# AdaLN block: chunked gated linear recurrence plus gated feed-forward network

A Trainium2 kernel in Tile, and a series of changes to it. Each change is traced through the code, then its result is given.

The kernel applies modulated norms, a recurrence over chunks of 64 tokens with a triangular inverse per chunk, and a feed-forward network to pairs of chunks. During setup, weights arrive as 22 `parts` in `st` tiles (twelve slots): `look` copies each part's low 16-bit halves into a `low` tile on `act`, and `counted()` sums those on `pe` into `bad`. Parts 0 to 5 go to `fw1`, `fw2` and `fw3` by copies on `dve`; `keep` writes parts 6 to 11 into `fhs[0]`, one of the DRAM tiles `fhs`, which `Ffn.stream` reads later. Each `stage()` ties every engine's new instructions behind the last one traced on that engine, while data dependences and tile slots order work across engines.

## The inputs

The reference program's inputs, by name, type and shape:

~~~text
L0_attn_out: float32 [4, 2048, 256]
L0_attn_Ww: float32 [256, 256]
L0_attn_Wr: float32 [256, 256]
L0_attn_decay: float32 [4]
L0_attn_log_alpha: float32 [4]
L0_ffn_w1_w: float32 [1024, 256]
L0_ffn_w1_s: float32 [1024]
L0_ffn_w2_w: float32 [1024, 256]
L0_ffn_w2_s: float32 [1024]
L0_ffn_h1_w: float32 [1024, 1024]
L0_ffn_h1_s: float32 [1024]
L0_ffn_h2_w: float32 [1024, 1024]
L0_ffn_h2_s: float32 [1024]
L0_ffn_w3_w: float32 [256, 1024]
L0_ffn_w3_s: float32 [256]
L0_c: float32 [4, 256]
L0_wmod: float32 [256, 1536]
~~~

## The kernel

This version passes the check below. Parts that the changes do not touch are left out, as marked.

~~~python
from contextlib import ExitStack, contextmanager
import numpy as np
import concourse.bass as bass
import concourse.tile as tile
from concourse import mybir
from concourse._compat import with_exitstack
F32 = mybir.dt.float32
FR = mybir.dt.float32r
BF = mybir.dt.bfloat16
U16 = mybir.dt.uint16
I32 = mybir.dt.int32
AF = mybir.ActivationFunctionType
ALU = mybir.AluOpType
AX = mybir.AxisListType
PSUM = bass.MemoryType.PSUM
DRAM = bass.MemoryType.DRAM
P = 128
C = 64
K = 32
IDENT = 0
KEPT = 128
DIFF, STRICT, PROW, TAIL = (KEPT + n for n in (0, 64, 128, 192))
NCONST = KEPT + 193
def constants():
    i = np.arange(P)
    t = (i % C)[:, None]
    col = np.arange(C)[None, :]
    out = np.zeros((P, NCONST), np.float32)
    out[:, IDENT:IDENT + P] = np.eye(P)
    out[:, DIFF:DIFF + C] = np.maximum(col - t, 0)
    out[:, STRICT:STRICT + C] = col > t
    out[:, PROW:PROW + C] = np.arange(C)
    out[:, TAIL] = C - 1 - i % C
    return out
def over(ap, dim, n):
    shape = list(ap.shape)
    shape.insert(dim, n)
    return ap.unsqueeze(dim).to_broadcast(shape)
class Engine:
    def __init__(self, eng):
        self.eng, self.last = eng, None
    def __getattr__(self, name):
        make = getattr(self.eng, name)
        def call(*args, **kwargs):
            made = make(*args, **kwargs)
            self.last = made.ins
            return made
        return call
@with_exitstack
def adaln_block_kernel(ctx: ExitStack, tc: tile.TileContext, x_in, ww, wr, decay, log_alpha, w1, w2, h1, h2, w3, scol,
                       s3, c_t, wmod, consts, out):
    nc = tc.nc
    B, T, D = x_in.shape
    H = decay.shape[0]
    HID = w1.shape[1]
    NK, NH = D // P, HID // P
    NS = T // C
    NP = NS // 2
    N = 2 * B * C
    EPS = 1e-5
    pe, dve, act, pool, sp = (Engine(e) for e in (nc.tensor, nc.vector, nc.scalar, nc.gpsimd, nc.sync))
    engines = (pe, dve, act, pool, sp)
    @contextmanager
    def stage():
        with ExitStack() as stack:
            for e in engines:
                if e.last is not None:
                    stack.enter_context(tc.issue_after(e.last))
            yield
    cp = ctx.enter_context(tc.tile_pool(name="const", bufs=1))
    ps2 = ctx.enter_context(tc.tile_pool(name="ps2", bufs=2, space=PSUM))
    ps1 = ctx.enter_context(tc.tile_pool(name="ps1", bufs=1, space=PSUM))
    pf = ctx.enter_context(tc.tile_pool(name="pf", bufs=3, space=PSUM))
    dp = ctx.enter_context(tc.tile_pool(name="dram", bufs=1, space=DRAM))
    kept = cp.tile([P, KEPT], F32, name="kept")
    ident = kept[:, IDENT:IDENT + P]
    wwT = cp.tile([P, NK, D], F32, name="wwT")
    wrT = cp.tile([P, 2, NK, D], F32, name="wrT")
    sc = cp.tile([P, 4, NH], F32, name="sc")
    LT = cp.tile([P, 4, C], F32, name="LT")
    NLT = cp.tile([P, 4, C], F32, name="NLT")
    gpT = cp.tile([P, 2, C], F32, name="gpT")
    gtail = cp.tile([P, H], F32, name="gtail")
    gC = cp.tile([P, 2], F32, name="gC")
    mod = cp.tile([P, 6, 2, D], F32, name="mod")
    half = cp.tile([P, 8], F32, name="half")
    SA, CA, GA, SB, CB, GB = range(6)
    fw1 = cp.tile([P, NK, HID], FR, name="fw1")
    fw2 = cp.tile([P, NK, HID], FR, name="fw2")
    fw3 = cp.tile([P, NH, D], FR, name="fw3")
    flag = cp.tile([1, 1], I32, name="flag")
    ys = [cp.tile([P, 2, D], F32, name=f"y{n}") for n in range(6)]
    rks = [cp.tile([P, 2, D], F32, name=f"rk{n}") for n in range(2)]
    keys = [cp.tile([P, 2, 2, 2, C + 1], F32, name=f"keys{n}") for n in range(2)]
    vs = [cp.tile([P, 2, D], F32, name=f"v{n}") for n in range(2)]
    rkgs = [cp.tile([P, 2, 2, 2, C], F32, name=f"rkg{n}") for n in range(2)]
    xn0 = rkgs[0].rearrange("q p n b t -> q (p n b t)").rearrange("q (n d) -> q n d", n=2)
    wkgs = [cp.tile([P, 2, D], F32, name=f"wkg{n}") for n in range(2)]
    hid = cp.tile([P, 2, D], F32, name="hid")
    IT = cp.tile([P, 2, 8, C], F32, name="IT")
    E = cp.tile([P, 2, 8, C], F32, name="E")
    S = cp.tile([P, 2, 4, C], F32, name="S")
    U = cp.tile([P, K, K], F32, name="U")
    Z = cp.tile([P, 16, K], F32, name="Z")
    Dm = cp.tile([P, 2, 8, K], F32, name="Dm")
    firsts = xn0, Dm.rearrange("q s u i -> q (s u i)").rearrange("q (n d) -> q n d", n=2)
    d1 = dp.tile([4, 2, 8, K, K], F32, name="d1")
    d2 = dp.tile([K, 4, 2, 8, K], F32, name="d2")
    fhs = [dp.tile([NH, P, NH, P], F32, name=f"fh{n}") for n in range(2)]
    dve.memset(half, -0.5)
    pool.memset(keys[0], 0.0)
    pool.memset(S, 0.0)
    pool.memset(wkgs[0], 0.0)
    ap = ctx.enter_context(tc.tile_pool(name="att", bufs=1))
    st = ctx.enter_context(tc.tile_pool(name="stats", bufs=2))
    def move(out, in_):
        sp.dma_start(out=out, in_=in_)
    def heads(t):
        return t.rearrange("q n (a d) -> q (n a) d", d=C)
    def load(s):
        for b in range(2):
            move(out=ys[s % 6][C * b:C * b + C], in_=x_in[b::2, s * C:(s + 1) * C, :].rearrange("q t d -> t q d"))
    def moments(s, tag="bs"):
        x = ys[s % 6]
        mv = st.tile([P, 2, 2], F32, tag="mv" + tag, name="mv", bufs=2)
        for n in range(2):
            bs = st.tile([P, 6], F32, tag="bs", name="bs")
            dve.bn_stats(bs, x[:, n, :])
            dve.bn_aggr(mv[:, n, :], bs)
        rs = st.tile([P, 2], F32, tag="rs" + tag, name="rs", bufs=2)
        dve.tensor_scalar(rs, mv[:, :, 1], EPS, None, ALU.add)
        pool.tensor_tensor(rs, rs, half[:, 0:2], ALU.pow)
        return mv, rs
    def modulated(to, s, got, shift, scale):
        x, (mv, rs) = ys[s % 6], got
        for n in range(2):
            dve.scalar_tensor_tensor(to[:, n, :], x[:, n, :], mv[:, n, 0:1], mod[:, scale, n, :], ALU.subtract, ALU.mult)
        for n in range(2):
            dve.scalar_tensor_tensor(to[:, n, :], to[:, n, :], rs[:, n:n + 1], mod[:, shift, n, :], ALU.mult, ALU.add)
    def local_hidden(s, hid, got):
        modulated(hid, s, got, SA, CA)
    def local_squares(hid):
        sq = ap.tile([P, 2, D], F32, tag="xn", name="sq")
        act.activation(sq, hid, AF.Square)
        return sq
    def local_sizes(sq):
        rn = st.tile([P, 8], F32, tag="rn", name="rn")
        dve.tensor_reduce(rn, heads(sq), AX.X, ALU.add)
        dve.tensor_scalar(rn, rn, 1e-24, None, ALU.max)
        pool.tensor_tensor(rn, rn, half, ALU.pow)
        return rn
    def local_units(s, hid, rn):
        pool.tensor_tensor(heads(rks[s % 2]), heads(hid), over(rn, 2, C), ALU.mult)
    def local_residual(s, hid):
        x = ys[s % 6]
        t = ap.tile([P, 2, D], F32, tag="tmp", name="gh")
        pool.tensor_tensor(t, hid, mod[:, GA], ALU.mult)
        pool.tensor_tensor(x, x, t, ALU.add)
    def local_keys(s, hid):
        key, rk = keys[s % 2], rks[s % 2]
        tp = ps2.tile([P, 2, 2, 2, P], F32, tag="a2", name="tp")
# ... lines 162 to 166 left out
        if s > 0:
            act.copy(k4[:, :, 0:1], old[:, :, C:C + 1])
        act.copy(k4[:, :, 1:C + 1], tp[:, 1].rearrange("q p n (b t) -> q (p n b) t", t=C))
        hT = ap.tile([P, 2, 2, P], F32, tag="hT", name="hT")
        act.copy(hT[:, :, 0, :], tp[:, 0, :, 0, :])
        act.copy(hT[:, :, 1, :].rearrange("q p (b t) -> q p b t", t=C)[:, :, ::-1, :],
                 tp[:, 0, :, 1, :].rearrange("q p (b t) -> q p b t", t=C))
        return hT
    def local_reads(s):
        pool.tensor_tensor(rkgs[s % 2].rearrange("q p n b t -> q p (n b) t"),
                           keys[s % 2].rearrange("q p n b t -> q p (n b) t")[:, :, :, 1:C + 1], over(gpT, 2, 4), ALU.mult)
    def local_shift(s):
        rk, wkg = rks[s % 2], wkgs[s % 2]
        for b in range(2):
            if s > 0:
                move(out=wkg[C * b:C * b + 1], in_=rks[1 - s % 2][C * b + C - 1:C * b + C])
            move(out=wkg[C * b + 1:C * b + C], in_=rk[C * b:C * b + C - 1])
    def local_writes(s):
        w4 = wkgs[s % 2].rearrange("q n (a d) -> q n a d", d=C)
        pool.tensor_tensor(w4, w4, over(over(gtail, 1, 2), 3, C), ALU.mult)
    def local_values(s, hT):
        vp = ps1.tile([P, 2, D], F32, tag="a1", name="vp")
        for n in range(2):
            for k in range(NK):
                pe.matmul(vp[:, n, :], lhsT=hT[:, k, n, :], rhs=wwT[:, k, :], start=k == 0, stop=k == NK - 1)
        act.copy(vs[s % 2], vp)
    def local_grams(s, now=True):
        i, key = s % 2, keys[s % 2]
        G = ps2.tile([P, 2, 2, 256], F32, tag="a2", name="G")
# ... lines 196 to 203 left out
        def mask(m):
            to, at_, by = ((E, 0, NLT), (IT, 1, LT))[m]
            dve.tensor_tensor(to[:, i].rearrange("q (a n) t -> q a n t", n=2), g4[:, :, :, at_:at_ + C], over(by, 2, 2),
                              ALU.mult)
        if now:
            mask(0)
            mask(1)
        return mask
    def local_begin():
# ... lines 213 to 217 left out
        for g in range(2):
            move(out=U[C * g:C * g + C], in_=d1.rearrange("x s u j i -> (x s u) j i"))
        pool.memset(Z, 0.0)
        diag = Z.rearrange("q c i -> q (c i)")
        for g in range(2):
            pool.memset(diag[C * g:C * g + C, g::K + 2], 1.0)
    def local_inverse(j):
        n, w = j // 2 + 1, K - 1 - j
        t = ap.tile([P, 16, K], F32, tag="zt", name="zt")
        dve.tensor_tensor(t[:, 0:n, 0:w], Z[:, 0:n, j:j + 1].to_broadcast([P, n, w]), over(U[:, j, j + 1:K], 1, n),
                          ALU.mult)
        dve.tensor_tensor(Z[:, 0:n, j + 1:K], Z[:, 0:n, j + 1:K], t[:, 0:n, 0:w], ALU.add)
    def local_blocks():
        dst = d2.rearrange("(c g) x s u i -> g (x s u) c i", g=2)
        for g in range(2):
            move(out=dst[g], in_=Z[C * g:C * g + C])
        E4 = E.rearrange("q s (a n) i -> q (s a) n i", n=2)
        for b in range(2):
            for k in range(2):
                for n in range(2):
                    r = slice(C * (b ^ n) + K * k, C * (b ^ n) + K * k + K)
                    move(out=E4[r, :, n, K * k:K * k + K],
                         in_=d2[:, 2 * b + k].rearrange("j s (a n) i -> j (s a) n i", n=2)[:, :, n, :])
    def local_diagonal():
        E4, D4 = (t.rearrange("q s (a n) i -> q (s a) n i", n=2) for t in (E, Dm))
        dve.transpose(D4[:, :, 0, :], E4[:, :, 0, 0:K])
        for b in range(2):
            dve.transpose(D4[C * b:C * b + K, :, 1, :], E4[C * (1 - b):C * (1 - b) + K, :, 1, 0:K])
    def local_merge1():
        yp = ps2.tile([P, 2, 512], F32, tag="a2", name="yp")
        for i in range(2):
            for u in range(8):
                for b in range(2):
                    a, e, n, m = C * b, C * (b ^ u % 2), u % 2, (4 * i + u // 2) * K
                    pe.matmul(yp[e + K:e + C, n, m:m + K], lhsT=E[a:a + K, i, u, K:C], rhs=Dm[a:a + K, i, u, :],
                              start=True, stop=True)
        Y = ap.tile([P, 2, 8, K], F32, tag="zt", name="Y")
        for b in range(2):
            r = slice(C * b + K, C * b + C)
            act.copy(Y.rearrange("q s (a n) i -> q n (s a) i", n=2)[r],
                     yp[r, :, 0:8 * K].rearrange("q n (a i) -> q n a i", i=K))
        return Y
    def local_merge2(Y):
        ep = ps1.tile([P, 2, 8, K], F32, tag="a1", name="ep")
        for i in range(2):
            for u in range(8):
                for b in range(2):
                    a = C * b
                    pe.matmul(ep[a:a + K, i, u, :], lhsT=Y[a + K:a + C, i, u, :], rhs=E[a + K:a + C, i, u, K:C],
                              start=True, stop=True)
        for b in range(2):
            r = slice(C * b, C * b + K)
            act.copy(E[r, :, :, K:C], ep[r])
    UNITS = [(p, n, h, b) for p in range(2) for n in range(2) for h in range(2) for b in range(2)]
    BY_NH = [(p, n, h, b) for p in range(2) for b in range(2) for n in range(2) for h in range(2)]
    BY_NB = [(p, n, h, b) for p in range(2) for h in range(2) for n in range(2) for b in (1, 0)]
    def at(p, h):
        return slice(P * p + C * h, P * p + C * h + C)
    def rec_state(s):
        key, rkg, v = keys[s % 2], rkgs[s % 2], vs[s % 2]
        R = ps2.tile([P, 2, 512], F32, tag="a2", name="R")
        O = ps2.tile([P, 2, 512], F32, tag="a2", name="O")
# ... lines 280 to 289 left out
        oT = ap.tile([P, 4, 2, C], F32, tag="oT", name="oT", bufs=2)
        act.copy(oT.rearrange("q (p n) b t -> q n p (b t)", n=2), O[:, :, 0:256].rearrange("q n (p c) -> q n p c", p=2))
        return oT
    def rec_values(s):
        v = vs[s % 2]
        V = ps2.tile([P, 2, 512], F32, tag="a2", name="V")
        for p, n, h, b in BY_NB:
            q, e, u = slice(C * b, C * b + C), C * (b ^ n), 4 * h + 2 * p + n
            pe.matmul(V[q, n, at(p, h)], lhsT=E[e:e + C, s % 2, u, :], rhs=v[e:e + C, n, at(p, h)], start=True, stop=True)
        vn = ap.tile([P, 2, D], F32, tag="vn", name="vn")
        act.copy(vn, V[:, :, 0:D])
        return vn
    def rec_update(s, vn, oT):
        wkg = wkgs[s % 2]
        new = ps2.tile([P, 2, 2, 256], F32, tag="a2", name="new")
        OI, SS = new[:, :, 0, :], new[:, :, 1, :]
# ... lines 306 to 312 left out
        for p in range(2):
            m = slice(2 * p, 2 * p + 2)
            dve.scalar_tensor_tensor(S[:, :, m, :].rearrange("q b m e -> q b (m e)"),
                                     S[:, :, m, :].rearrange("q b m e -> q b (m e)"), gC[:, p:p + 1],
                                     SS[:, :, p * P:(p + 1) * P], ALU.mult, ALU.add)
        new4 = OI.rearrange("q b (m t) -> q m b t", t=C)
        if oT is None:
            oT = ap.tile([P, 4, 2, C], F32, tag="oT", name="oT", bufs=2)
# ... lines 321 to 324 left out
    def rec_out(s, oT):
        ap_ = ps1.tile([P, 2, D], F32, tag="a1", name="ap_")
        for n in range(2):
            for p in range(2):
                pe.matmul(ap_[:, n, :], lhsT=oT[:, 2 * p + n].rearrange("q b t -> q (b t)"), rhs=wrT[:, n, p, :],
                          start=p == 0, stop=p == 1)
        return ap_
    def rec_gain(s, ap_, eng=pool):
        y = ys[s % 6]
        t = ap.tile([P, 2, D], F32, tag="ga", name="ga")
        dve.tensor_tensor(t, ap_, mod[:, GA], ALU.mult)
        eng.tensor_tensor(y, y, t, ALU.add)
    def split(to, a, eng=None):
        act.copy(to[0], a)
        (eng or dve).tensor_tensor(to[1], a, to[0].bitcast(F32), ALU.subtract)
    def ffn_norm(s, got, xn=None):
        xn = ap.tile([P, 2, D], F32, tag="xn", name="xn") if xn is None else xn
        modulated(xn, s, got, SB, CB)
        return xn
    def ffn_turn(s, xn, hs, exact):
        tp = ps1.tile([P, NK, 2, P], F32, tag="a1", name="tpf")
        for k in range(NK):
            for n in range(2):
                pe.transpose(tp[:, k, n, :], xn[:, n, k * P:(k + 1) * P], ident)
        half_ = slice(s % 2 * B * C, (s % 2 + 1) * B * C)
        tp = tp.rearrange("q k n t -> q k (n t)")
        if exact:
            split([hs[:, :, 0, half_], hs[:, :, 1, half_]], tp)
        else:
            act.copy(hs[:, :, 0, half_], tp)
    class Ffn:
        GATED, GELU, LAST = 16, 64, 8
        UNITS = GATED + GELU + LAST
        def __init__(self, g, hs, fp, exact):
            self.g, self.a, self.fp, self.exact = g, hs, fp, exact
            self.parts = 2 if exact else 1
            self.next, self.new, self.coming, self.todo, self.lower, self.at = None, [], [], None, [], 0
        def run(self):
            for n, _ in enumerate(self.fractions()):
                while self.lower and self.lower[0][0] <= n:
                    self.lower.pop(0)[1]()
                self.at = n + 1
                yield
        def fractions(self):
            for o in range(NH):
                yield from self.gated(o)
            for layer in range(2):
                for o in range(NH):
                    yield from self.hidden(layer, o)
            yield from self.last()
        def cost(self, n):
            if n < self.GATED:
                got = (0.75, 0.7 if n == self.GATED - 1 else 0) if n % 2 else (0, 1.3)
            elif n < self.GATED + self.GELU:
                got = (0.75 if n % 4 == 1 else 0, 1.8 if n % 4 == 3 else 0)
            else:
                got = (0.75 if n == self.GATED + self.GELU + 1 or n >= self.UNITS - 3 and n % 2 else 0, 0)
            return 0.92, *got
        def boundary(self, n):
            left = -(n + 1 - self.GATED) % 32
            return 0.92 * left if n >= self.GATED - 4 and 0 < left < 4 else None
        def ring(self, k):
            return self.fp.tile([P, k, P], FR if self.exact else F32, tag="w", name="w", bufs=3)
        def fetch(self, src, o):
            t = self.ring(src.shape[0] // P)
            nc.sync.dma_start(out=t, in_=src[:, o:o + P].rearrange("(k p) o -> p k o", p=P))
            return t
        def acts(self, o):
            if o == 0:
                self.next = self.fp.tile([P, NH, self.parts, N], FR if self.exact else F32, tag="act", name="act")
            to = self.next[:, o, 0, :]
            if self.exact:
                to = self.fp.tile([P, N], F32, tag="raw", name="raw", bufs=4)
            return to
        def done(self, o, to, eng=dve, wait=0):
            if self.exact:
                high, low = (self.next[:, o, n, :] for n in range(2))
                act.copy(high, to)
                self.lower.append((self.at + wait, lambda: eng.tensor_tensor(low, to, high.bitcast(F32), ALU.subtract)))
            if o == NH - 1:
                self.a = self.next
        def product(self, ps, w, units):
            count = w.shape[1] * self.parts
            for m in range(count):
                k, i = divmod(m, self.parts)
                pe.matmul(ps, lhsT=w[:, k, :], rhs=self.a[:, k, i, :], start=m == 0, stop=m == count - 1)
                if (m + 1) * units % count == 0 and m < count - 1:
                    yield
        def gated(self, o):
            pair = []
            for w, src in ((fw1, w1), (fw2, w2)):
                ps = pf.tile([P, N], F32, tag="f", name="ps1")
                w = w[:, :, o * P:o * P + P] if self.exact else self.fetch(src, o * P)
                yield from self.product(ps, w, 1)
                pair.append(ps)
                if len(pair) == 1:
                    to = self.acts(o)
                    act.activation(to, ps, AF.Silu, scale=sc[:, 0, o:o + 1])
                    if self.todo:
                        self.done(*self.todo)
                    yield
            dve.scalar_tensor_tensor(to, pair[1], sc[:, 1, o:o + 1], to, ALU.mult, ALU.mult)
            self.todo = o, to, pool
            if o == NH - 1:
                self.done(o, to, wait=2)
# ... lines 430 to 432 left out
        def stream(self, m):
            if self.exact and m < 2 * NH:
                w = self.ring(NH)
                self.coming.append(w)
                act.dma_start(out=w.bitcast(F32), in_=fhs[m // NH][m % NH])
        def hidden(self, layer, o):
            ps = pf.tile([P, N], F32, tag="f", name="ps2")
            w = self.coming.pop(0) if self.exact else self.fetch((h1, h2)[layer], o * P)
            yield from self.product(ps, w, 4)
            to = self.acts(o)
            act.activation(to, ps, AF.Gelu, scale=sc[:, 2 + layer, o:o + 1])
            self.done(o, to, wait=2)
            self.stream(layer * NH + o + 3)
            yield
        def last(self):
            ps = [pf.tile([P, 2, D], F32, tag="f", name="ps3") for i in range(2)]
            most, count = (NH - 1) * self.parts, NH * self.parts
            def some(i, n, ms):
                at_ = slice((2 * i + n) * P, (2 * i + n + 1) * P)
                for d in (0,) if self.exact else range(0, D, P):
                    w = fw3 if self.exact else self.fetch(w3, d)
                    for m in ms if self.exact else range(count):
                        k, j = divmod(m, self.parts)
                        pe.matmul(ps[i][:, n, d:d + w.shape[2]], lhsT=self.a[:, k, j, at_], rhs=w[:, k, :],
                                  start=m == 0, stop=m == count - 1)
            for i in range(2):
                if self.exact:
# ... lines 460 to 462 left out
            for i in range(2):
                some(i, 0, range(most, count))
                some(i, 1, range(count))
                t = ap.tile([P, 2, D], F32, tag="gb", name="gb")
                dve.tensor_tensor(t, ps[i], mod[:, GB], ALU.mult)
                self.new.append((2 * self.g + i, t))
                if self.g == NP - 1:
# ... lines 470 to 472 left out
        def store(self, eng):
            s, t = self.new.pop(0)
            y = ys[s % 6]
            eng.tensor_tensor(y, y, t, ALU.add)
            for b in range(2):
                rows = out[b::2, s * C:(s + 1) * C, :].rearrange("q t d -> t q d")
                move(out=rows, in_=y[C * b:C * b + C])
    with tc.tile_pool(name="setup", bufs=1) as su:
        wmv = wmod.rearrange("(k p) o -> p k o", p=P)
        wm = [su.tile([P, NK, 2 * D], F32, name=f"wm{n}") for n in range(3)]
        act.dma_start(out=wm[0], in_=wmv[:, :, 0:2 * D])
        cT = su.tile([P, NK, B], F32, name="cT")
        move(out=cT, in_=c_t.rearrange("(k p) b -> p k b", p=P))
        dec = su.tile([P, 2, H], F32, name="dec")
        move(out=dec[:, 0, :], in_=decay.partition_broadcast(P))
        load(0)
        load(1)
        sk = su.tile([P, NCONST - KEPT], F32, name="sk")
        move(out=sk, in_=consts[:, KEPT:NCONST])
        move(out=kept, in_=consts[:, 0:KEPT])
        move(out=dec[:, 1, :], in_=log_alpha.partition_broadcast(P))
        load(2)
        move(out=wwT, in_=ww.rearrange("(k p) o -> p k o", p=P))
        parts = [(t, w, k) for t, w in ((fw1, w1), (fw2, w2)) for k in range(NK)]
        parts += [(fw3, w3, k) for k in range(0, NH, 4)] + [(fhs[n], w, k) for n, w in enumerate((h1, h2)) for k in range(NH)]
        staged, seen, known, gone = [], [], [], []
        def fetch(count):
            for n in range(count):
                t = su.tile([P, HID], F32, tag="st", name="st", bufs=12)
                _, w, k = parts[len(staged)]
                staged.append(t)
                k2 = HID // w.shape[1]
                act.dma_start(out=t.rearrange("q (k o) -> q k o", k=k2),
                              in_=w[P * k:P * (k + k2), :].rearrange("(k p) o -> p k o", p=P))
        bad = pf.tile([1, 512], F32, tag="f", name="bad")
        ones = su.tile([P, 1], BF, name="ones")
        def look(count):
            for n in range(len(seen), len(seen) + count):
                with stage():
                    low = su.tile([P, HID], BF, tag="low", name="low", bufs=9)
                    act.copy(low, staged[n].bitcast(U16).rearrange("q (o e) -> q o e", e=2)[:, :, 0])
                seen.append(low)
        def counted():
            while len(known) < len(seen):
                n = len(known)
                known.append(n)
                with stage():
                    for m in range(2):
                        pe.matmul(bad, lhsT=ones, rhs=seen[n][:, 512 * m:512 * m + 512], start=n == 0 and m == 0,
                                  stop=n == len(parts) - 1 and m == 1)
        def keep(count):
            for n in range(count):
                at_ = 6 + len(gone)
                to, w, k = parts[at_]
                gone.append(at_)
                with stage():
                    act.dma_start(out=to[:, :, k, :].rearrange("o p c -> p o c"),
                                  in_=staged[at_].rearrange("q (o c) -> q o c", c=P))
        def part(at_, n):
            return sk[:, at_ - KEPT:at_ - KEPT + n]
        sg = su.tile([P, NK * B + H], F32, name="sg")
        gam = sg[:, NK * B:]
        act.activation(sg[:, 0:NK * B], cT.rearrange("q k b -> q (k b)"), AF.Sigmoid)
        act.activation(gam, dec[:, 0, :], AF.Sigmoid)
        scT = su.tile([P, NK, B], F32, name="scT")
        dve.tensor_tensor(scT.rearrange("q k b -> q (k b)"), cT.rearrange("q k b -> q (k b)"), sg[:, 0:NK * B], ALU.mult)
        scb = su.tile([P, NK, B, C], F32, name="scb")
        dve.tensor_copy(scb, over(scT, 3, C))
        with stage():
            fetch(8)
        lg = su.tile([P, H], F32, name="lg")
        with stage():
            act.activation(lg, gam, AF.Ln)
        def rows(n, k):
            return scb[:, k, 2 * n:2 * n + 2, :].rearrange("q b t -> q (b t)")
        def modulation(j):
            got = []
            for n in range(2):
                ps = pf.tile([P, 2, D], F32, tag="f", name="ps_mod")
                for k in range(NK):
                    pe.matmul(ps, lhsT=rows(n, k), rhs=wm[j][:, k, :], start=k == 0, stop=k == NK - 1)
                got.append(ps)
            return got
        with stage():
            got = [moments(0), moments(1)]
            for n, ps in enumerate(modulation(0)):
                dve.tensor_copy(mod[:, SA, n, :], ps[:, 0, :])
                dve.tensor_scalar(mod[:, CA, n, :], ps[:, 1, :], 1.0, None, ALU.add)
            lgc = su.tile([P, 2], F32, name="lgc")
            for h in range(2):
                r = slice(C * h, C * h + C)
                act.copy(lgc[r, :], lg[r, :].rearrange("q (p h) -> q h p", h=2)[:, h, :])
            for p in range(2):
                for h in range(2):
# ... lines 567 to 572 left out
        hids = [su.tile([P, 2, D], F32, name=f"hid{n}") for n in range(3)] + [hid]
        def begin(s, got):
            local_hidden(s, hids[s], got)
            sq = ap.tile([P, 2, D], F32, tag="xn", name="sq")
            dve.tensor_tensor(sq, hids[s], hids[s], ALU.mult)
            return local_sizes(sq)
        with stage():
            rn = begin(0, got[0])
            local_units(0, hids[0], rn)
        with stage():
            rn = begin(1, got[1])
            local_units(1, hids[1], rn)
            dve.tensor_tensor(LT, LT, over(part(STRICT, C), 1, 4), ALU.mult)
            dve.tensor_scalar(NLT, LT, -1.0, None, ALU.mult)
        with stage():
            hT0 = local_keys(0, hids[0])
        with stage():
            local_values(0, hT0)
        with stage():
            hT1 = local_keys(1, hids[1])
            masks = [local_grams(0, False), local_grams(1, False)]
        with stage():
            masks[0](0)
            masks[1](0)
        with stage():
            local_begin()
            local_shift(0)
            local_shift(1)
            masks[0](1)
            masks[1](1)
            got = moments(2)
        with stage():
            local_values(1, hT1)
        look(6)
        with stage():
            rn = begin(2, got)
        with stage():
            for n in range(6):
                to, w, k = parts[n]
                k2 = HID // w.shape[1]
                dve.tensor_copy(to[:, k:k + k2, :].rearrange("q k o -> q (k o)"), staged[n])
            local_units(2, hids[2], rn)
        with stage():
            first = su.tile([K, K], F32, name="first")
            act.copy(first, U[P - K:P, 0, :])
            fetch(4)
            move(out=wm[1], in_=wmv[:, :, 2 * D:4 * D])
            move(out=wm[2], in_=wmv[:, :, 4 * D:6 * D])
            load(3)
            move(out=wrT[:, 0], in_=wr.rearrange("(k p) o -> p k o", p=P))
            for h in range(2):
                move(out=wrT[C * (1 - h):C * (1 - h) + C, 1], in_=wr.rearrange("(k h p) o -> h p k o", h=2, p=C)[h])
            s3b = su.tile([P, D], F32, name="s3b")
            move(out=s3b, in_=s3.partition_broadcast(P))
            move(out=sc, in_=scol)
        for j in range(K - 1):
            with stage():
                local_inverse(j)
        alc = su.tile([P, 2, 2], F32, name="alc")
        with stage():
            for h in range(2):
                r = slice(C * h, C * h + C)
                for n in range(2):
                    act.copy(alc[r, n, :], dec[r, 1, :].rearrange("q (p h) -> q h p", h=2)[:, h ^ n, :])
            act.activation(alc, alc, AF.Exp)
        with stage():
            for n, ps in enumerate(modulation(1)):
                act.copy(mod[:, GA, n, :], ps[:, 0, :])
                act.copy(mod[:, SB, n, :], ps[:, 1, :])
        keep(4)
        with stage():
            hT = local_keys(2, hids[2])
        with stage():
            for n, ps in enumerate(modulation(2)):
                act.activation(mod[:, CB, n, :], ps[:, 0, :], AF.Identity, bias=1.0)
                act.copy(mod[:, GB, n, :], ps[:, 1, :])
        look(3)
        def bounded(to):
            ab = su.tile([P, D], F32, tag="size", name="size", bufs=2)
            dve.scalar_tensor_tensor(ab, to, -1.0, to, ALU.mult, ALU.max)
            dve.tensor_scalar(ab, ab, 0.25, None, ALU.max)
            dve.tensor_scalar(to, to, 0.0, 2.0, ALU.is_ge, ALU.mult)
            dve.scalar_tensor_tensor(to, to, -1.0, ab, ALU.add, ALU.mult)
        with stage():
            local_blocks()
            pool.tensor_copy(first[:, 0:1], Z[0:K, K // 2 - 1, K - 1:K])
            pool.memset(ones, 1.0)
        counted()
        with stage():
            for n in range(2):
                bounded(mod[:, GA, n, :])
            local_writes(0)
            local_writes(1)
            local_reads(1)
        with stage():
            local_diagonal()
            act.copy(first[:, 0:1], Dm[0:K, 1, 7, K - 1:K])
            fetch(4)
        keep(2)
        with stage():
            fetch(2)
        with stage():
            Y = local_merge1()
            local_residual(0, hids[0])
        with stage():
            got = moments(3)
            for p in range(2):
                for n in range(2):
                    dve.tensor_scalar(wrT[:, n, p, :], wrT[:, n, p, :], alc[:, n, p:p + 1], None, ALU.mult)
        with stage():
            local_merge2(Y)
            local_residual(1, hids[1])
        with stage():
            vn = rec_values(0)
            rn = begin(3, got)
        with stage():
            oT = rec_update(0, vn, None)
            local_shift(2)
            local_units(3, hid, rn)
            local_residual(2, hids[2])
        look(1)
        keep(2)
        with stage():
            fetch(4)
        with stage():
            oT1 = rec_state(1)
        with stage():
            vn = rec_values(1)
        look(2)
        with stage():
            for n in range(2):
                bounded(mod[:, GB, n, :])
            dve.tensor_tensor(mod[:, GB], mod[:, GB], over(s3b, 1, 2), ALU.mult)
        with stage():
            a = rec_out(0, oT)
        with stage():
            rec_gain(0, a, dve)
        with stage():
            oT = rec_update(1, vn, oT1)
        with stage():
            got = moments(0)
            a = rec_out(1, oT)
            local_shift(3)
        look(2)
        with stage():
            local_values(2, hT)
# ... lines 719 to 723 left out
        with stage():
            rec_gain(1, a, dve)
        look(4)
        counted()
        some = su.tile([1, 1], F32, name="some")
        with stage():
            got = moments(1)
        look(2)
        counted()
        with stage():
            ffn_norm(1, got, firsts[1])
        look(22 - len(seen))
        counted()
        with stage():
            for m in range(2):
# ... lines 739 to 750 left out
    COSTS = {"state": (1.05, 0.75, 0.6, (("a2", 2.6), ("a2", 2.6))), "merge1": (0.5, 0, 1.2, (("a2", 2.4),)),
# ... lines 752 to 757 left out
    class Beside:
        RANK = ("diag", "merge1", "merge2", "V", "update", "state1", "gram", "begin", "blocks", "keys", "gain", "out", "fmom",
                "norm", "turn", "units1", "row", "state0", "units0", "sizes", "squares", "shift", "reads", "values",
                "writes", "residual", "hidden", "mom", "load")
        SHARED = {"squares": "sizes", "norm": "turn"}
        APART = ("row", "mom", "hidden", "sizes")
        def __init__(self, exact, fp, done):
            self.exact, self.fp, self.hs, self.had = exact, fp, None, {}
            self.t, self.dve, self.act, self.limit, self.gated, self.taken, self.ahead = 0.0, 0.0, 0.0, None, False, False, False
            self.free = {"a1": [0.0], "a2": [0.0, 0.0]}
            self.done = dict.fromkeys(done, -20.0) | {("begin", 1): -2.0}
            self.todo = []
            for g in range(NP):
                self.pair(g)
            self.todo.sort(key=lambda e: self.RANK.index(f"{e[0][0]}{e[0][1] % 2}" if e[0][0] in ("state", "units") else e[0][0]))
        def add(self, kind, s, what, args, after, to=None):
            if (kind, s) not in self.done:
                self.todo.append(((kind, s), what, args, after, to))
        def step(self, s):
            oT = f"oT{s % 2}"
            self.add("state", s, rec_state, (s,), [("update", s - 1, 2.8), ("out", s - 2, 0), ("reads", s, 2.5)], oT)
            self.add("V", s, rec_values, (s,), [("merge2", s // 2, 4.2), ("state", s, 3.6), ("values", s, 3.5)], "vn")
            self.add("update", s, rec_update, (s, "vn", oT), [("V", s, 2.2), ("writes", s, 2.0)], oT)
            self.add("out", s, rec_out, (s, oT), [("update", s, 4.0), ("gain", s - 1, 0)], "ap")
            self.add("gain", s, rec_gain, (s, "ap"), [("out", s, 1.9), ("residual", s, 3.5)])
            self.add("fmom", s, lambda s: moments(s, "f"), (s,), [("gain", s, 3.0), ("norm", s - 2, 0)], f"fmv{s % 2}")
            self.add("norm", s, ffn_norm, (s, f"fmv{s % 2}"), [("fmom", s, 2.8), ("turn", s - 1, 0)], "xn")
            self.add("turn", s, self.turn, (s, "xn"), [("norm", s, 2.6)] + ([("gated", s // 2 - 1, 0)] if s > 1 else []))
        def local(self, s):
# ... lines 787 to 793 left out
            self.add("units", s, local_units, (s, hid, "rn"), [("sizes", s, 1.5), ("shift", s - 1, 0), ("keys", s - 2, 0)])
            self.add("residual", s, local_residual, (s, hid), [("units", s, 0)])
            self.add("keys", s, local_keys, (s, hid), [("units", s, 4.0), ("values", s - 1, 0), ("gram", s - 2, 0),
                                                       ("state", s - 2, 0), ("reads", s - 2, 0)], "hT")
# ... lines 798 to 802 left out
        def pair(self, g):
            a, b = 2 * g, 2 * g + 1
            if g > 0:
                self.add("diag", g, local_diagonal, (), [("blocks", g, 10.0)])
                self.add("merge1", g, local_merge1, (), [("diag", g, 2.2)], "Y")
                self.add("merge2", g, local_merge2, ("Y",), [("merge1", g, 3.2)])
            self.step(a)
# ... lines 810 to 817 left out
        def turn(self, s, xn):
            if s % 2 == 0:
                self.hs = self.fp.tile([P, NK, 2 if self.exact else 1, N], FR if self.exact else F32, tag="hs",
                                       name="hs", bufs=1)
            ffn_turn(s, xn, self.hs, self.exact)
        def ready(self, key, after):
# ... lines 824 to 837 left out
            for k in set(tiles):
                t = max(t, sorted(self.free[k])[tiles.count(k) - 1])
            return t
        def hinders(self, n, soon):
            key = self.todo[n][0]
            kept = self.t, self.dve, self.act, {k: list(v) for k, v in self.free.items()}
            self.takes(key)
            self.t = kept[0]
            late = any(m < n and kept[0] < r < kept[0] + 4 and self.todo[m][0][0] not in self.APART
                       and (self.ready(self.todo[m][0], self.todo[m][3]) or 0) > r + 0.1 for r, m in soon)
            self.t, self.dve, self.act, self.free = kept
            return late
        def takes(self, key):
            on_pe, on_dve, on_act, tiles = COSTS.get(key[0], (0, 0, 0, ()))
            start = self.t
            self.passed(on_pe, on_dve, on_act)
            for k, time in tiles:
                self.free[k].sort()
                self.free[k][0] = max(start + time, self.dve + 0.3 if on_dve else 0, self.act + 0.3 if on_act else 0)
            if key[0] == "gain":
                self.free["a1"] = [self.dve + 0.3]
# ... lines 859 to 871 left out
        def run(self, until=None):
            while True:
                soon = [(r, n) for n, e in enumerate(self.todo) if (r := self.ready(e[0], e[3])) is not None]
                now = next((n for r, n in soon if r <= self.t and not self.hinders(n, soon)), None)
                if now is not None:
                    self.issue(self.todo[now])
                elif until and until not in self.done:
                    self.t = max(self.t + 0.2, min(soon)[0])
                else:
                    return
        def passed(self, on_pe, on_dve, on_act):
            self.t += on_pe
            if on_dve:
                self.dve = max(self.dve, self.t) + on_dve
            if on_act:
                self.act = max(self.act, self.t) + on_act
    SET_UP = [(kind, s) for s in range(4) for kind in (
# ... lines 889 to 893 left out
    def steps(exact):
        for e in engines:
            e.last = None
        with tc.tile_pool(name="ffn", bufs=2) as fp:
# ... lines 898 to 902 left out
            for g in range(NP):
# ... lines 904 to 907 left out
                while True:
# ... lines 909 to 915 left out
                    if before and n == Ffn.GATED + 1:
                        with stage():
                            before.store(pool)
                        beside.done["store", 2 * g - 1] = beside.t
                    if g < NP - 1 and n == Ffn.UNITS - 3:
                        with stage():
                            f.store(pool)
                        beside.done["store", 2 * g] = beside.t
                    if n == Ffn.GATED - 1:
# ... lines 925 to 932 left out
def kernel(**inputs):
# ... lines 934 to 946 left out
    for name, a in given.items():
        a = np.ascontiguousarray(a)
        arrays[f"in_{name}_dram"] = a
        args.append(nc.dram_tensor(f"in_{name}_dram", a.shape, mybir.dt.from_np(a.dtype), kind="ExternalInput").ap())
    shape = g["L0_attn_out"].shape
    args.append(nc.dram_tensor("out_0_dram", shape, F32, kind="ExternalOutput").ap())
# ... lines 953 to 957 left out
~~~

## The check

Each version is built for the chip and then run in the instruction-level simulator with its race detector on. The run must end, and the outputs must be finite and agree with the reference within bounds. A version can fail by a data race (a PSUM bank conflict among them), a semaphore race, a deadlock, NaN or inf, wrong values, a read of memory that it has not written, or a refusal by the build. The simulator fills memory that was never written with NaN and refuses most reads of bytes that still belong to an earlier tile. Tile gives a tile its slot at its first write; tiles of one tag take their slots in the order in which the code first writes them, while other ready work may be reordered; a deadlock over slots is found when the kernel is built.

## Change 1, to the kernel above

~~~diff
--- before.py
+++ after.py
@@ -528,6 +528,12 @@
                 with stage():
                     act.dma_start(out=to[:, :, k, :].rearrange("o p c -> p o c"),
                                   in_=staged[at_].rearrange("q (o c) -> q o c", c=P))
+        def bulk(count, more=1):
+            for n in range(count):
+                look(1)
+                keep(1)
+                with stage():
+                    fetch(min(more, len(parts) - len(staged)))
         def part(at_, n):
             return sk[:, at_ - KEPT:at_ - KEPT + n]
         sg = su.tile([P, NK * B + H], F32, name="sg")
@@ -603,7 +609,7 @@
             got = moments(2)
         with stage():
             local_values(1, hT1)
-        look(6)
+        look(8)
         with stage():
             rn = begin(2, got)
         with stage():
~~~

The change defines an uncalled helper `bulk` and raises the first `look(6)` to `look(8)`, so eleven `low` tiles are written before the first `counted()`. Two things are to be checked: whether each `low` copy past the ninth waits only on `counted()` matmuls that need nothing queued behind that copy, and whether every later `look` indexes a part that `fetch` has already put in `staged`.

Tag `low` has nine slots. `look(8)` copies parts 0 to 7 and `look(3)` adds 8, 9 and 10, so copies 9 and 10 wait for the slots of parts 0 and 1, which the `counted()` matmuls for `n` 0 and 1 free. Those follow `modulation(2)` on `pe` and read `ones`, written by `pool.memset(ones, 1.0)`. `bad` takes one of three `f` slots, whose `ps_mod` tiles are read in stages traced ahead of `look(3)`. Nothing here is tied behind copy 9 on `act`, so both copies get slots and matmuls 2 to 10 follow.

`fetch(8)` has filled `staged` with parts 0 to 7 when `look(8)` indexes them. `staged` holds 12 before `look(3)`, 18 before `look(1)` takes part 11, and 22 after the last `fetch(4)`. Parts 11 to 19 are nine copies for nine freed slots; after the next `counted()`, `look(2)` takes 20 and 21, and `look(22 - len(seen))` loops zero times. The helper `bulk` adds no instruction.

Verdict: it passes the check.

Result: the version passed the check.

## Change 2, to the kernel above

~~~diff
--- before.py
+++ after.py
@@ -509,7 +509,7 @@
         def look(count):
             for n in range(len(seen), len(seen) + count):
                 with stage():
-                    low = su.tile([P, HID], BF, tag="low", name="low", bufs=9)
+                    low = su.tile([P, HID], BF, tag="low", name="low", bufs=8)
                     act.copy(low, staged[n].bitcast(U16).rearrange("q (o e) -> q o e", e=2)[:, :, 0])
                 seen.append(low)
         def counted():
~~~

The change lowers `bufs` of tag `low` in `look` from nine to eight, leaving all calls of `look` and `counted()` as they are. Two things are to be checked: whether the ninth `low` tile before the first `counted()` can get a slot from a matmul that needs nothing behind its copy on `act`, and whether the same holds for the looks between the first and second `counted()`.

`look(6)` and `look(3)` copy parts 0 to 8, nine copies for eight slots. Copy 8 waits for the slot of part 0, which the two `counted()` matmuls with `n` 0 free. On `pe` these come after `modulation(2)`. They read `ones`, which `pool` sets, and copy 0, and they write `bad`, whose `f` slot comes from a `ps_mod` tile read in a stage ahead of `look(3)`. Copies on `act` traced after copy 8 feed none of this, so copy 8 runs and matmuls 1 to 8 follow.

The first `counted()` thus frees all eight slots. The next looks, 1 + 2 + 2 + 4, copy parts 9 to 17: eight take the free slots and copy 17 waits for part 9's matmul. That matmul is in the second `counted()`, and its `stage()` edge leads to `pe` work traced before `look(4)`; on `act` only instructions traced after copy 17 are tied behind it. Parts 18 to 21 then take slots freed by matmuls already traced.

Verdict: it passes the check.

Result: the version passed the check.

## Change 3, on top of change 2

~~~diff
--- before.py
+++ after.py
@@ -646,7 +646,7 @@
             for n, ps in enumerate(modulation(2)):
                 act.activation(mod[:, CB, n, :], ps[:, 0, :], AF.Identity, bias=1.0)
                 act.copy(mod[:, GB, n, :], ps[:, 1, :])
-        look(3)
+        look(2)
         def bounded(to):
             ab = su.tile([P, D], F32, tag="size", name="size", bufs=2)
             dve.scalar_tensor_tensor(ab, to, -1.0, to, ALU.mult, ALU.max)
~~~

The change turns the `look(3)` ahead of `bounded` into `look(2)`, so each later `look` starts one part earlier in `staged`. Two things are to be checked: whether the looks before the second `counted()` can all get slots among eight `low` buffers, and whether every `staged` tile whose slot the last `fetch(4)` needs has its `look` copy ahead of that fetch on `act`.

`look(6)` and `look(2)` fill the eight `low` slots with parts 0 to 7, and the first `counted()` frees them all. Before the second come 1 + 2 + 2 + 4 copies, parts 8 to 16; copy 16 waits for part 8's matmul, whose `stage()` edge leads only to earlier `pe` work. Taken alone, the `low` slots suffice.

Tag `st` has twelve slots. Parts 12 to 17 take those of parts 0 to 5, leaving 6 to 17 as holders. Ahead of the last `fetch(4)`, `keep` has reached part 11 but `look` only part 8, so just 6, 7 and 8 have all readers in front. Their three slots serve parts 18, 19 and 20.

Part 21 needs a fourth. Part 9 is the next to be read, by the `look(2)` after `rec_values(1)`. That copy is tied by `tc.issue_after(e.last)` behind the copies of `rec_values(1)` and `rec_state(1)`, and so behind the DMA of part 21 on `act`. The DMA waits for the copy and the copy for the DMA.

Verdict: it deadlocks.

Result: the version deadlocked.

~~~text
DeadlockException: Deadlock detected!
Tile st_764 (needed by I-765, InstDMACopy from kernel.py::45) is waiting for a slot of tag 'st' (without tag= or offset=, a tile's tag is its name) of pool 'setup' (bufs=12); all of that tag's slots are held by st_373, st_375, st_377, st_575, st_577, st_579, st_581, st_585, st_587, st_758, st_760, st_762.
If the tiles on a line above must be live at the same time, raise bufs= for their tag or give some of them another tag.
  line 953, in kernel: with tile.TileContext(nc, schedule_with_timeline_sim=True) as tc:
~~~

## Change 4, to the kernel above

~~~diff
--- before.py
+++ after.py
@@ -646,7 +646,7 @@
             for n, ps in enumerate(modulation(2)):
                 act.activation(mod[:, CB, n, :], ps[:, 0, :], AF.Identity, bias=1.0)
                 act.copy(mod[:, GB, n, :], ps[:, 1, :])
-        look(3)
+        look(4)
         def bounded(to):
             ab = su.tile([P, D], F32, tag="size", name="size", bufs=2)
             dve.scalar_tensor_tensor(ab, to, -1.0, to, ALU.mult, ALU.max)
~~~

The change raises the `look(3)` ahead of `bounded` to `look(4)`, so ten `low` tiles are written before the first `counted()`. Two things are to be checked: whether the tenth `low` copy waits only on a `counted()` matmul that needs nothing queued behind that copy on `act`, and whether each later `look` finds its part fetched into `staged` and a free `low` slot.

`look(6)` copies parts 0 to 5 and `look(4)` parts 6 to 9: ten copies for nine `low` slots. Copy 9 waits until part 0 is released by the `counted()` matmuls with `n` 0. These follow `modulation(2)` on `pe` and read copy 0 and `ones`. `pool.memset(ones, 1.0)` is tied only to earlier `pool` work, and `bad` gets its `f` slot from a `ps_mod` tile read in a stage ahead of `look(4)`. None of it is queued behind copy 9 on `act`, so the copy runs and matmuls 1 to 9 free every slot.

`staged` holds 12 parts when `look(4)` indexes up to 9, and 18 when `look(1)` takes part 10. After the last `fetch(4)` it holds 22; that fetch can use the slots of parts 6 to 9, all looked at and kept ahead of it. Looks of 1 + 2 + 2 + 4 bring parts 10 to 18, nine copies for nine free slots. After the second `counted()`, `look(2)` takes 19 and 20, and `look(22 - len(seen))` takes 21.

Verdict: it passes the check.

Result: the version passed the check.

## Change 5, to the kernel above

~~~diff
--- before.py
+++ after.py
@@ -656,8 +656,6 @@
         with stage():
             local_blocks()
             pool.tensor_copy(first[:, 0:1], Z[0:K, K // 2 - 1, K - 1:K])
-            pool.memset(ones, 1.0)
-        counted()
         with stage():
             for n in range(2):
                 bounded(mod[:, GA, n, :])
@@ -665,14 +663,9 @@
             local_writes(1)
             local_reads(1)
         with stage():
-            local_diagonal()
-            act.copy(first[:, 0:1], Dm[0:K, 1, 7, K - 1:K])
-            fetch(4)
-        keep(2)
-        with stage():
-            fetch(2)
-        with stage():
-            Y = local_merge1()
+            for n in range(2):
+                bounded(mod[:, GB, n, :])
+            dve.tensor_tensor(mod[:, GB], mod[:, GB], over(s3b, 1, 2), ALU.mult)
             local_residual(0, hids[0])
         with stage():
             got = moments(3)
@@ -680,8 +673,15 @@
                 for n in range(2):
                     dve.tensor_scalar(wrT[:, n, p, :], wrT[:, n, p, :], alc[:, n, p:p + 1], None, ALU.mult)
         with stage():
+            local_diagonal()
+            act.copy(first[:, 0:1], Dm[0:K, 1, 7, K - 1:K])
+            fetch(6)
+        keep(2)
+        with stage():
+            Y = local_merge1()
+            local_residual(1, hids[1])
+        with stage():
             local_merge2(Y)
-            local_residual(1, hids[1])
         with stage():
             vn = rec_values(0)
             rn = begin(3, got)
~~~

The change removes the `ones` memset and first `counted()`, merges two fetches into `fetch(6)`, adds an earlier bounding and scaling of `mod[:, GB]`, and reorders the merge stages. Two things are to be checked: whether every `low` copy ahead of the remaining `counted()` calls can get a slot without waiting on work behind it, and whether `ones` is written before `counted()` reads it.

`look(6)` and `look(3)` put parts 0 to 8 into all nine `low` slots. With the `counted()` after `local_blocks()` gone, their matmuls move to the next `counted()`, traced after `look(4)`. Before that, `look(1)` copies part 9 and needs a tenth slot, so copy 9 on `act` waits for part 0's matmul.

That matmul is tied on `pe`, through the stages between, behind the last matmul of `rec_out(1, oT)`. Its `lhsT` is what `rec_update(1, vn, oT1)` hands on, and both inputs come from `act`: `act.copy(oT.rearrange(...` in `rec_state(1)` and `act.copy(vn, V[:, :, 0:D])` in `rec_values(1)`. Through `tc.issue_after(e.last)` both copies stand behind `look(1)`. So copy 9 waits for `pe`, `pe` for those copies, and those copies for copy 9.

At the second place, the diff drops `pool.memset(ones, 1.0)`, though `counted()` still reads `ones`. It also leaves the later `bounded(mod[:, GB, n, :])` stage, so `s3b` multiplies `mod[:, GB]` twice. The slot circle stops the build before either can show.

Verdict: it deadlocks.

Result: the version deadlocked.

~~~text
DeadlockException: Deadlock detected!
Tile low_750 (needed by I-751, InstTensorCopy from kernel.py::45) is waiting for a slot of tag 'low' (without tag= or offset=, a tile's tag is its name) of pool 'setup' (bufs=9); all of that tag's slots are held by low_340, low_342, low_344, low_346, low_348, low_350, low_526, low_528, low_530.
If the tiles on a line above must be live at the same time, raise bufs= for their tag or give some of them another tag.
  line 953, in kernel: with tile.TileContext(nc, schedule_with_timeline_sim=True) as tc:
~~~
